# A change to a kernel

A Trainium2 kernel in raw Bass. Each change is traced through the code before it is run; then its result is given, and at the end why.

## The inputs

From the reference program:

~~~python
kernel_name = 'mk_seq_postln_d1_jaxref_r8_d81b5e'
_drawn_inputs = setup_inputs
def setup_inputs(seed: int=0):
    np.random.seed(seed)
    _w = jnp.asarray
    def _L0_attn_setup():
        import jax, jax.numpy as jnp
        import numpy as np
        D_MODEL = 128
        D_STATE = 128
        BATCH = 8
        SEQ = 512
        key = jax.random.key(seed)
        ks = jax.random.split(key, 10)
        s = 0.1
        return {'x': jax.random.normal(ks[0], (BATCH, SEQ, D_MODEL), dtype=jnp.float32), 'Wi': jax.random.normal(ks[1], (D_STATE, D_MODEL), dtype=jnp.float32) * 0.02, 'bi': jnp.zeros((D_STATE,), dtype=jnp.float32), 'Ws': jax.random.normal(ks[2], (D_STATE, D_MODEL), dtype=jnp.float32) * 0.02, 'bs': jnp.zeros((D_STATE,), dtype=jnp.float32), 'Wo': jax.random.normal(ks[3], (D_MODEL, D_STATE), dtype=jnp.float32) * 0.02, 'bo': jnp.zeros((D_MODEL,), dtype=jnp.float32), 'A': jax.random.normal(ks[4], (D_STATE, D_STATE), dtype=jnp.float32) * s, 'B': jax.random.normal(ks[5], (D_STATE, D_STATE), dtype=jnp.float32) * s, 'C': jax.random.normal(ks[6], (D_STATE, D_STATE), dtype=jnp.float32) * s}
    _L0_attn_in = _L0_attn_setup()
    def _L0_ffn_setup():
        import jax, jax.numpy as jnp
        import numpy as np
        DIM = 128
        HIDDEN = 384
        SCALE = 1.0 / 127.0
        def _dequant(w_int, dtype):
            return w_int.astype(dtype) * jnp.asarray(SCALE, dtype)
        key = jax.random.key(seed)
        k_x, k_g, k_u, k_d = jax.random.split(key, 4)
        x = jax.random.normal(k_x, (4, 256, DIM), dtype=jnp.float32)
        w_gate = jax.random.randint(k_g, (HIDDEN, DIM), -127, 128, dtype=jnp.int32)
        w_up = jax.random.randint(k_u, (HIDDEN, DIM), -127, 128, dtype=jnp.int32)
        w_down = jax.random.randint(k_d, (DIM, HIDDEN), -127, 128, dtype=jnp.int32)
        return {'x': x, 'w_gate': w_gate, 'w_up': w_up, 'w_down': w_down}
    _L0_ffn_in = _L0_ffn_setup()
    _d = {'L0_attn_x': _L0_attn_in['x'], 'L0_attn_Wi': _L0_attn_in['Wi'], 'L0_attn_bi': _L0_attn_in['bi'], 'L0_attn_Ws': _L0_attn_in['Ws'], 'L0_attn_bs': _L0_attn_in['bs'], 'L0_attn_Wo': _L0_attn_in['Wo'], 'L0_attn_bo': _L0_attn_in['bo'], 'L0_attn_A': _L0_attn_in['A'], 'L0_attn_B': _L0_attn_in['B'], 'L0_attn_C': _L0_attn_in['C'], 'L0_ffn_w_gate': _L0_ffn_in['w_gate'], 'L0_ffn_w_up': _L0_ffn_in['w_up'], 'L0_ffn_w_down': _L0_ffn_in['w_down']}
    _x0 = _d['L0_attn_x']
    _d['L0_attn_x'] = jax.random.normal(jax.random.fold_in(jax.random.key(seed), 1), (8, 512, 128), dtype=_x0.dtype)
    del _x0
    return _d
def setup_inputs(seed=0):
    import zlib
    import numpy as np
    out = dict(_drawn_inputs(seed))
    spreads = {'L0_attn_bi': (0.0, 0.1), 'L0_attn_bs': (0.0, 0.1), 'L0_attn_bo': (0.0, 0.1)}
    factors = {}
    for name, (base, spread) in spreads.items():
        noise = np.random.default_rng([zlib.crc32(name.encode()), seed]).standard_normal(out[name].shape)
        drawn = base * np.exp(spread * noise) if base else spread * noise
        out[name] = jnp.asarray(drawn.astype(out[name].dtype))
    for name, factor in factors.items():
        out[name] = (out[name] * factor).astype(out[name].dtype)
    return out
~~~

## The kernel

This version passes the check below. Parts that the changes do not touch are left out, as marked.

~~~python
import concourse.bass as bass
from concourse import mybir
from contextlib import ExitStack
BATCH, SEQ, D, HIDDEN = 8, 512, 128, 384
STEPS = 16
BLK = STEPS * BATCH
NBLK = SEQ // STEPS
HT = HIDDEN // D
EPS = 1e-5
SCALE = 1.0 / 127.0
RSQRT_MAGIC = 0x5F3759DF - 0x40000000 - 0x00400000
NEWTON = 3
X_EARLY = 8
X_CHUNKS = [(0, BLK), (BLK, 2 * BLK), (2 * BLK, 4 * BLK), (4 * BLK, X_EARLY * BLK),
            (X_EARLY * BLK, SEQ * BATCH)]
EARLY = 72
LATE = BLK - EARLY
EPS_COLUMN = (D * EPS) ** 0.5
WARM = 512
COLS = 32
HEAD = 40
def post_ln_recurrent_block(nc, x_t, w_chain, w_out, bo_row, w_gate_up, w_down, out):
    fp32, int32 = mybir.dt.float32, mybir.dt.int32
    ALU = mybir.AluOpType
    TANH = mybir.ActivationFunctionType.Tanh
    SQUARE = mybir.ActivationFunctionType.Square
    COPY = mybir.ActivationFunctionType.Copy
    ctx = ExitStack()
    with ctx:
        def sb(name, shape, dt=fp32):
            return ctx.enter_context(nc.sbuf_tensor(name, shape, dt))
        def bank(name):
            return ctx.enter_context(nc.psum_tensor(name, [128, 512], fp32))
        def sem(name):
            return ctx.enter_context(nc.semaphore(name))
        x_sb = sb("x_sb", [D, SEQ * BATCH])
        wc = sb("wc", [D, 4 * D + 2])
        A_T, B_T, Wi, Ws = (wc[:, i * D:(i + 1) * D] for i in range(4))
# ... lines 39 to 47 left out
        AWs_T, BWi_T = prev_x_T[:, 0:D], prev_x_T[:, D:2 * D]
# ... lines 49 to 54 left out
        warm = nc.const_aps.tensor(1.0, [128, 512], mybir.dt.bfloat16)
# ... lines 56 to 81 left out
        last_eps = sb("last_eps", [BLK, 1])
        raw_gate = sb("raw_gate", [D, HT, LATE])
        gate_late, both_late = sb("gate_late", [D, HT, LATE]), sb("both_late", [D, HT, LATE])
        th_late = sb("th_late", [D, HT, LATE])
        gt_early = sb("gt_early", [D, HT, EARLY])
        hid_last = sb("hid_last", [D, HT, BLK])
        pre = [bank("pre_even"), bank("pre_odd")]
        mix_bank = [bank("mix_even"), bank("mix_odd")]
        gate_ps, up_ps, down_ps = (bank(n) for n in ("gate_ps", "up_ps", "down_ps"))
        warm_ps = bank("warm_ps")
        def mix(parity):
            return mix_bank[parity][:, 0:D]
        def x1T(parity):
            return mix_bank[parity][:, D:D + BLK]
        def z(k, i, parity):
            at = i * BATCH
            if isinstance(k, int) and k == 0 and i == 0:
                return mix_bank[0][:, 0:BATCH]
            if isinstance(k, int) and k == 0 and at < HEAD:
                return pre[1][:, at:at + BATCH]
            return pre[parity][:, at:at + BATCH]
        last_sum_T = pre[0][:, 0:BLK]
        late_sum = mix_bank[0][0:LATE, 0:D + 1]
        early_mean = mix_bank[1][0:EARLY, 0:1]
        early_roots = mix_bank[1][:, D:D + EARLY]
        late_roots = mix_bank[1][:, 2 * D:2 * D + LATE]
        late_gate = pre[1][:, 0:HT * LATE]
        late_up = mix_bank[0][:, 2 * D:2 * D + HT * LATE]
        last_down = warm_ps
        bwi_loaded, aws_loaded, wo_loaded, ffn_loaded = sem("bwi_loaded"), sem("aws_loaded"), sem("wo_loaded"), sem("ffn_loaded")
        x_loaded = [sem(f"x_loaded{i}") for i in range(len(X_CHUNKS))]
        consts_ready = sem("consts_ready")
        products = sem("products")
        folded = sem("folded")
        centred = sem("centred")
        weights_ready = sem("weights_ready")
        x_blk_ready = sem("x_blk_ready")
        x_blk_used = sem("x_blk_used")
        z_ready = sem("z_ready")
        h_ready = sem("h_ready")
        mix_ready = sem("mix_ready")
        x1_ready = sem("x1_ready")
        x1T_ready, x1T_copied = sem("x1T_ready"), sem("x1T_copied")
        gate_ready, up_ready = sem("gate_ready"), sem("up_ready")
        th_ready = sem("th_ready")
        hid_ready = sem("hid_ready")
        down_ready = sem("down_ready")
        y_ready = sem("y_ready")
        y_stored = [sem("y_stored_even"), sem("y_stored_odd")]
        dve_step = sem("dve_step")
        var_ready, root_ready = sem("var_ready"), sem("root_ready")
        squares_ready = sem("squares_ready")
        early_squares_ready, early_mean_ready = sem("early_squares_ready"), sem("early_mean_ready")
        sum_T_ready, sum_T_copied = sem("sum_T_ready"), sem("sum_T_copied")
        roots_spread = sem("roots_spread")
        late_gate_ready, raw_copied, gate_scaled = sem("late_gate_ready"), sem("raw_copied"), sem("gate_scaled")
        last_eps_ready = sem("last_eps_ready")
        LAST = NBLK - 1
        block = ctx.enter_context(nc.Block())
        @block.sync
        def _(sp):
# ... lines 143 to 146 left out
            a, b = X_CHUNKS[1]
            sp.dma_start(x_sb[:, a:b], x_t[:, a:b]).then_inc(x_loaded[1], 16)
            sp.dma_start(wo[:], w_out[:, :]).then_inc(wo_loaded, 16)
            sp.dma_start(bo_sb[:], bo_row[:, :]).then_inc(wo_loaded, 16)
# ... lines 151 to 154 left out
            a, b = X_CHUNKS[2]
            sp.dma_start(x_sb[:, a:b], x_t[:, a:b]).then_inc(x_loaded[2], 16)
            sp.wait_ge(h_ready, 19)
            a, b = X_CHUNKS[3]
            sp.dma_start(x_sb[:, a:b], x_t[:, a:b]).then_inc(x_loaded[3], 16)
            def store(k, parity):
                sp.wait_ge(y_ready, k + 2)
                sp.dma_start(out[bass.ds(k * BLK, BLK), :], y[:, parity, :]).then_inc(y_stored[parity], 16)
# ... lines 163 to 166 left out
            a, b = X_CHUNKS[4]
            sp.dma_start(x_sb[:, a:b], x_t[:, a:b]).then_inc(x_loaded[4], 16)
            with nc.sync.Fori(2, NBLK // 2 - 1) as j:
                store(j * 2, 0)
# ... lines 171 to 176 left out
        def _(pool):
# ... lines 178 to 195 left out
            pool.wait_ge(consts_ready, 12)
            def copy_x(k, parity, first=False):
                if not first:
                    pool.wait_ge(x_blk_used, k - 1)
                if first and parity == 0:
                    nc.gpsimd.tensor_copy(x_blk[:, parity, BATCH:BATCH + BLK],
                                          x_sb[:, 0:BLK]).then_inc(x_blk_ready, 1)
                else:
                    nc.gpsimd.tensor_copy(x_blk[:, parity, :],
                                          x_sb[:, bass.ds(k * BLK - BATCH, BATCH + BLK)]
                                          ).then_inc(x_blk_ready, 1)
            pool.wait_ge(x_loaded[0], 16)
            copy_x(0, 0, first=True)
            pool.wait_ge(x_loaded[1], 16)
            copy_x(1, 1, first=True)
            pool.wait_ge(x_loaded[2], 16)
            copy_x(2, 0)
# ... lines 213 to 221 left out
            def power(n, rows, var):
                nc.gpsimd.tensor_tensor(root[0:rows, n:n + 1], var, minus_half[0:rows, :],
                                        ALU.pow).then_inc(root_ready, 1)
# ... lines 225 to 229 left out
            pool.wait_ge(squares_ready, 1)
            power(3, LATE, square_sum[0:LATE, 0, :])
            pool.wait_ge(var_ready, 4)
            power(4, BLK, mean_var[:, 2, 1:2])
            pool.wait_ge(squares_ready, 2)
            power(5, BLK, square_sum[:, 1, :])
        @block.scalar
        def _(act):
            a, b = X_CHUNKS[0]
            act.dma_start(wc[:, 2 * D:3 * D], w_chain[:, 2 * D:3 * D]).then_inc(bwi_loaded, 16)
            act.dma_start(wc[:, 3 * D:4 * D + 2], w_chain[:, 3 * D:4 * D + 2]).then_inc(aws_loaded, 16)
            act.dma_start(x_sb[:, a:b], x_t[:, a:b]).then_inc(x_loaded[0], 16)
            nc.scalar.preload_act_table(TANH)
            def chain_tanh(k, i, parity):
                act.wait_ge(z_ready, k * STEPS + i + 1)
                nc.scalar.activation(h[:, parity, i * BATCH:(i + 1) * BATCH],
                                     z(k, i, parity), TANH).then_inc(h_ready, 1)
            def gate_tanh(k, j):
                act.wait_ge(gate_ready, k + 1)
                nc.scalar.activation(th[:, j, :], gate_ps[:, j * BLK:(j + 1) * BLK], TANH,
                                     scale=0.5).then_inc(th_ready, 1)
            def period(k, parity, ffn=True):
                for i in range(STEPS):
                    chain_tanh(k, i, parity)
                    if ffn and 10 <= i < 10 + HT:
                        gate_tanh(k - 1, i - 10)
# ... lines 256 to 265 left out
            def square_sums(n, rows, v):
                nc.scalar.activation(squares[0:rows, n, :], v, SQUARE, scale=D ** -0.5,
                                     accum_out=square_sum[0:rows, n, :]).then_inc(squares_ready, 1)
            act.wait_ge(gate_ready, LAST + 1)
            nc.scalar.activation(th[:, :, 0:EARLY], gate_ps[:, 0:HT * BLK].rearrange(
                "p (j n) -> p j n", j=HT)[:, :, 0:EARLY], TANH, scale=0.5).then_inc(th_ready, 1)
            act.wait_ge(mix_ready, LAST + 1)
            square_sums(0, LATE, late_sum)
            act.wait_ge(late_gate_ready, 1)
            nc.scalar.activation(raw_gate[:], late_gate.rearrange("p (j n) -> p j n", j=HT),
                                 COPY).then_inc(raw_copied, 1)
            act.wait_ge(gate_scaled, 1)
            nc.scalar.activation(th_late[:, 0, :], gate_late[:, 0, :], TANH, scale=0.5).then_inc(th_ready, 1)
            act.wait_ge(gate_scaled, 2)
            nc.scalar.activation(th_late[:, 1:HT, :], gate_late[:, 1:HT, :], TANH, scale=0.5).then_inc(th_ready, 1)
            act.wait_ge(down_ready, LAST + 1)
            square_sums(1, BLK, last_down[:, 0:D + 1])
        @block.tensor
        def _(pe):
            def mm(out, lhsT, rhs, start, stop):
                for c in range(0, D, COLS):
                    last = nc.tensor.matmul(out[c:c + COLS, :], lhsT[:, c:c + COLS], rhs,
                                            start=start, stop=stop, skip_group_check=True)
                return last
            def chain_step(k, i, parity):
                at = i * BATCH
                rhs = h[:, parity, at - BATCH:at] if i else h[:, 1 - parity, BLK - BATCH:BLK]
                pe.wait_ge(h_ready, k * STEPS + i)
                mm(z(k, i, parity), A_T, rhs, start=False,
                   stop=True).then_inc(z_ready, 1)
            def pre_x(k, parity):
                pe.wait_ge(x_blk_ready, k + 1)
                mm(pre[parity][:, 0:BLK], BWi_T, x_blk[:, parity, BATCH:BATCH + BLK],
                   start=True, stop=False)
            def pre_prev_x(parity):
                mm(pre[parity][:, 0:BLK], AWs_T, x_blk[:, parity, 0:BLK], start=False, stop=False)
            def pre_bias(parity):
                mm(pre[parity][:, 0:BLK], ident[:], z_wide[:], start=False, stop=True)
            def keep_warm(columns):
                mm(warm_ps[:, 0:columns], warm[:, 0:128], warm[:, 0:columns], start=True, stop=True)
            def mm_rows(out, lhsT, rhs, rows, start, stop, first=0):
                for c in range(first, rows, COLS):
                    d = min(c + COLS, rows)
                    last = nc.tensor.matmul(out[c:d, :], lhsT[:, c:d], rhs,
                                            start=start, stop=stop, skip_group_check=True)
                return last
            def mm_halves(out, lhsT, rhs, start, stop):
                for c in range(0, D, D // 2):
                    last = nc.tensor.matmul(out[c:c + D // 2, :], lhsT[:, c:c + D // 2], rhs,
                                            start=start, stop=stop, skip_group_check=True)
                return last
            def mix_bias(parity):
                mm(mix(parity), row0[:], out_bias[:, 0:D], start=True, stop=False)
            def mix_x(parity):
                mm(mix(parity), x_blk[:, parity, BATCH:BATCH + BLK], mix_x_T[:], start=False,
                   stop=False).then_inc(x_blk_used, 1)
            def mix_h(parity):
                mm(mix(parity), h[:, parity, :], WoC_T[:], start=False,
                   stop=True).then_inc(mix_ready, 1)
            def turn_x1(k, parity):
                pe.wait_ge(x1_ready, k + 1)
                mm(x1T(parity), x1[:, parity, :], ident[:], start=True,
                   stop=True).then_inc(x1T_ready, 1)
            def gate(k, j):
                pe.wait_ge(x1T_copied, k + 1)
                last = mm(gate_ps[:, j * BLK:(j + 1) * BLK], wgu[:, j * D:(j + 1) * D], x1_T[:],
                          start=True, stop=True)
                if j == HT - 1:
                    last.then_inc(gate_ready, 1)
            def up(j):
                last = mm(up_ps[:, j * BLK:(j + 1) * BLK], wgu[:, HIDDEN + j * D:HIDDEN + (j + 1) * D],
                          x1_T[:], start=True, stop=True)
                if j == HT - 1:
                    last.then_inc(up_ready, 1)
            def residual(k):
                pe.wait_ge(y_ready, k + 1)
                mm(down_ps[:, 0:D], x1_T[:], ident[:], start=True, stop=False)
            def down(k, j):
                pe.wait_ge(hid_ready, k + 1)
                if isinstance(k, int) and k == 0 and j == 0:
                    pe.wait_ge(weights_ready, 2)
                last = mm(down_ps[:, 0:D], hid[:, j, :], wd[:, j * D:(j + 1) * D],
                          start=False, stop=(j == HT - 1))
                if j == HT - 1:
                    last.then_inc(down_ready, 1)
            def period(k, parity, down_job=True):
                for i in range(STEPS):
                    chain_step(k, i, parity)
                    if not down_job and 1 <= i < 5:
                        keep_warm(WARM)
                    if i == 0:
                        mix_h(1 - parity)
# ... lines 358 to 367 left out
                    if i == 8:
                        if not down_job:
                            pe.wait_ge(weights_ready, 1)
                        gate(k - 1, 0)
                        gate(k - 1, 1)
                    if i == 9:
                        gate(k - 1, 2)
                    if 10 <= i < 10 + HT:
                        up(i - 10)
                    if i == 13:
                        pre_bias(1 - parity)
                    if i == 14:
                        mix_bias(parity)
                    if i == 15:
                        mix_x(parity)
            for columns in (496, 496, 496, 496, 496, 288):
                keep_warm(columns)
            pe.wait_ge(bwi_loaded, 32)
            mm(gate_ps[:, 0:D], Wi, B_T, start=True, stop=True).then_inc(products, 1)
            pe.wait_ge(aws_loaded, 32)
            mm(up_ps[:, 0:D], Ws, A_T, start=True, stop=True).then_inc(products, 1)
            mm(z(0, 0, 0), B_T, bi_head[:, 0:BATCH], start=True, stop=False)
            pe.wait_ge(folded, 1)
            pe.wait_ge(x_loaded[0], 16)
            mm(z(0, 0, 0), BWi_T, x_sb[:, 0:BATCH], start=False, stop=True).then_inc(z_ready, 1)
            mm(pre[1][:, BATCH:HEAD], BWi_T, x_sb[:, BATCH:HEAD], start=True, stop=False)
            mm(pre[1][:, BATCH:HEAD], B_T, bi_head, start=False, stop=False)
            mm(pre[1][:, BATCH:HEAD], A_T, bs_head, start=False, stop=False)
            pe.wait_ge(folded, 2)
            mm(pre[1][:, BATCH:HEAD], AWs_T, x_sb[:, 0:HEAD - BATCH], start=False, stop=True)
            for i in range(1, STEPS):
                chain_step(0, i, 0)
                if i in (3, 8, 10, 13):
                    keep_warm(WARM)
                if i == 1:
                    mm(pre[0][:, HEAD:BLK], BWi_T, x_sb[:, HEAD:BLK], start=True, stop=False)
                    mm(down_ps[:, 0:1], A_T, bs_col, start=True, stop=False)
                    mm(down_ps[:, 0:1], B_T, bi_col, start=False, stop=True).then_inc(products, 1)
                if i == 2:
                    mm(pre[0][:, HEAD:BLK], AWs_T, x_sb[:, HEAD - BATCH:BLK - BATCH], start=False,
                       stop=False)
                if i == 4:
                    pe.wait_ge(folded, 3)
                    mm(pre[0][:, HEAD:BLK], ident[:], z_wide[:, HEAD:BLK], start=False, stop=True)
                if i == 5:
                    pre_x(1, 1)
                if i == 6:
                    pre_prev_x(1)
                if i == 7:
                    pre_bias(1)
                if i == 9:
                    pe.wait_ge(centred, 1)
                    mm(gate_ps[:, 0:D], C, Wo_T, start=True, stop=True).then_inc(products, 1)
                if i == 11:
                    pe.wait_ge(folded, 4)
                    mm(up_ps[:, 0:D], Ws, WoC_T[:], start=True, stop=True).then_inc(products, 1)
                if i == 12:
                    nc.tensor.matmul(down_ps[0:1, 0:D], bs_col, WoC_T[:], start=True, stop=True,
                                     skip_group_check=True).then_inc(products, 1)
                if i == 14:
                    pe.wait_ge(folded, 6)
                    mix_bias(0)
                if i == 15:
                    mix_x(0)
            period(1, 1, down_job=False)
            period(2, 0)
            with nc.tensor.Fori(1, NBLK // 2 - 1) as j:
                period(j * 2 + 1, 1)
                period(j * 2 + 2, 0)
            x_last = x_blk[:, 1, BATCH:BATCH + BLK]
            late_x = x_last[:, EARLY:BLK]
            early_h, late_h = h[:, 1, 0:EARLY], h[:, 1, EARLY:BLK]
            done = BLK - BATCH
            def early(out, weights, j, product):
                return product(out[:, j * BLK:j * BLK + EARLY], weights, x1_last[:, 0:EARLY],
                               start=True, stop=True)
            def late(out, weights, j):
                return mm_halves(out[:, j * LATE:(j + 1) * LATE], weights, x1_last[:, EARLY:BLK],
                                 start=True, stop=True)
            def spread_roots(out, n, rows, product):
                return product(out, root[:, n:n + 1].to_broadcast([BLK, D]), ident[:, 0:rows],
                               start=True, stop=True)
            gate_w = [wgu[:, j * D:(j + 1) * D] for j in range(HT)]
            up_w = [wgu[:, HIDDEN + j * D:HIDDEN + (j + 1) * D] for j in range(HT)]
            for i in range(STEPS):
                chain_step(LAST, i, 1)
# ... lines 454 to 473 left out
                if i == 10:
                    up(1)
                    mm_rows(late_sum, row0[:], out_bias[:], LATE, start=True, stop=False)
                if i == 11:
                    pe.wait_ge(early_squares_ready, 1)
                    mm_rows(early_mean, early_squares, mean_col[:], EARLY, start=True,
                            stop=True).then_inc(early_mean_ready, 1)
                    up(2)
                if i == 12:
                    mm_rows(late_sum[:, 0:D], late_x, mix_x_T[:], LATE, start=False, stop=False)
                if i == 13:
                    pe.wait_ge(root_ready, 3)
                    spread_roots(early_roots, 2, EARLY, mm).then_inc(roots_spread, 1)
                if i == 14:
                    residual(LAST - 1)
                    mm_rows(late_sum[:, 0:D], late_h, WoC_T[:], COLS, start=False, stop=True)
                if i == 15:
                    pe.wait_ge(x1T_copied, LAST + 1)
                    for j in range(HT):
                        last = early(gate_ps, gate_w[j], j, mm)
                    last.then_inc(gate_ready, 1)
                    mm(last_sum_T[:, EARLY:done], WoC_T[:], h[:, 1, EARLY:done], start=False, stop=True)
            pe.wait_ge(h_ready, SEQ)
            mm_rows(late_sum[:, 0:D], late_h, WoC_T[:], LATE, start=False, stop=True,
                    first=COLS).then_inc(mix_ready, 1)
            mm(last_sum_T[:, done:BLK], WoC_T[:], h[:, 1, done:BLK], start=False,
               stop=True).then_inc(sum_T_ready, 1)
            pe.wait_ge(hid_ready, LAST)
            for j in range(HT):
                last = early(up_ps, up_w[j], j, mm_halves)
            last.then_inc(up_ready, 1)
            pe.wait_ge(sum_T_copied, 1)
            for j in range(HT):
                last = late(late_gate, gate_w[j], j)
            last.then_inc(late_gate_ready, 1)
            pe.wait_ge(squares_ready, 1)
            for j in range(HT):
                last = late(late_up, up_w[j], j)
            last.then_inc(up_ready, 1)
            pe.wait_ge(root_ready, 4)
            spread_roots(late_roots, 3, LATE, mm_halves).then_inc(roots_spread, 1)
            pe.wait_ge(last_eps_ready, 1)
            mm_halves(last_down[:, D:D + 1], late_last, last_eps[:], start=True, stop=True)
            mm_halves(last_down[:, 0:D], x1_last, ident, start=True, stop=False)
            for j in range(HT):
                last = mm(down_ps[:, 0:D], hid[:, j, :], wd[:, j * D:(j + 1) * D],
                          start=False, stop=(j == HT - 1))
            last.then_inc(down_ready, 1)
            for j in range(HT):
                pe.wait_ge(hid_ready, LAST + 2 + min(j, 1))
                last = mm(last_down[:, 0:D], hid_last[:, j, :], wd[:, j * D:(j + 1) * D],
                          start=False, stop=(j == HT - 1))
            last.then_inc(down_ready, 1)
        @block.vector
        def _(dve):
            class Counter:
                at = 0
            def signal(ins):
                Counter.at = Counter.at + 1
                ins.then_inc(dve_step, 1)
                return Counter.at
            def scratch(n):
                return mv[:, n, 0:1], mv[:, n, 1:2], rs[:, n, 0:1], rs[:, n, 1:2], rs[:, n, 3:4]
            def root_pair(n):
                return rs[:, n, 1:3]
            def ln_stats(v, n):
                return signal(nc.vector.bn_stats(stats[:, n, :], v))
            def ln_moments(n, before):
                dve.wait_ge(dve_step, before)
                if not isinstance(before, int):
                    nc.vector.nop(nofuse=True)
                return signal(nc.vector.bn_aggr(mv[:, n, :], stats[:, n, :]))
            def ln_half(n, before):
                mean, var, nh, r, t = scratch(n)
                dve.wait_ge(dve_step, before)
                return signal(nc.vector.tensor_scalar(nh, var, EPS, -0.5, ALU.add, ALU.mult))
            def ln_guess(n, before):
                mean, var, nh, r, t = scratch(n)
                dve.wait_ge(dve_step, before)
                return signal(nc.vector.tensor_scalar(r.bitcast(int32), nh.bitcast(int32), -0.5,
                                                      float(RSQRT_MAGIC), ALU.mult, ALU.add))
            def ln_first(n, before):
                mean, var, nh, r, t = scratch(n)
                dve.wait_ge(dve_step, before)
                signal(nc.vector.scalar_tensor_tensor(out=t, in0=r, scalar=nh, in1=r,
                                                      op0=ALU.mult, op1=ALU.mult))
                return signal(nc.vector.tensor_tensor(rs[:, n, 2:3], nh, r, ALU.mult))
            def ln_square(n, before):
                mean, var, nh, r, t = scratch(n)
                dve.wait_ge(dve_step, before)
                return signal(nc.vector.tensor_tensor(t, rs[:, n, 2:3], r, ALU.mult))
            def ln_improve_pair(n, before):
                mean, var, nh, r, t = scratch(n)
                dve.wait_ge(dve_step, before)
                return signal(nc.vector.scalar_tensor_tensor(
                    out=root_pair(n), in0=t.to_broadcast([BLK, 2]), scalar=1.5, in1=root_pair(n),
                    op0=ALU.add, op1=ALU.mult))
            def ln_improve(n, before):
                mean, var, nh, r, t = scratch(n)
                dve.wait_ge(dve_step, before)
                return signal(nc.vector.scalar_tensor_tensor(out=r, in0=t, scalar=1.5, in1=r,
                                                             op0=ALU.add, op1=ALU.mult))
            def ln_out(dst, v, n, before, done):
                mean, var, nh, r, t = scratch(n)
                dve.wait_ge(dve_step, before)
                nc.vector.tensor_scalar(dst, v, mean, r, ALU.subtract, ALU.mult).then_inc(done, 1)
            def ln_root(n, at):
                at = ln_first(n, ln_guess(n, ln_half(n, ln_moments(n, at))))
                at = ln_improve_pair(n, at)
                at = ln_improve_pair(n, ln_square(n, at))
                return ln_improve(n, ln_square(n, at))
            assert NEWTON == 3
            LN_OPS = 5 + 2 * NEWTON
            def norm1(k, parity):
                dve.wait_ge(mix_ready, k + 1)
                v = mix(parity)
                ln_out(x1[:, parity, :], v, 0, ln_root(0, ln_stats(v, 0)), x1_ready)
            def copy_x1T(k, parity):
                dve.wait_ge(x1T_ready, k + 1)
                nc.vector.tensor_copy(x1_T[:], x1T(parity)).then_inc(x1T_copied, 1)
            def tiles(ps):
                return ps[:, 0:HT * BLK].rearrange("p (j n) -> p j n", j=HT)
            def gated_tiles(k):
                dve.wait_ge(th_ready, HT * (k + 1))
                return signal(nc.vector.scalar_tensor_tensor(
                    out=gt[:], in0=th[:], scalar=1.0, in1=tiles(gate_ps), op0=ALU.add, op1=ALU.mult))
            def hidden_tiles(k, gated):
                dve.wait_ge(dve_step, gated)
                dve.wait_ge(up_ready, k + 1)
                nc.vector.tensor_tensor(hid[:], gt[:], tiles(up_ps), ALU.mult).then_inc(hid_ready, 1)
            def hidden(k):
                hidden_tiles(k, gated_tiles(k))
            def norm2(k, parity, stored=None, down_ps=down_ps):
                dve.wait_ge(down_ready, k + 1)
                v = down_ps[:, 0:D]
                root = ln_root(1, ln_stats(v, 1))
                if stored is not None:
                    dve.wait_ge(y_stored[parity], stored * 16)
                ln_out(y[:, parity, :], v, 1, root, y_ready)
            dve.wait_ge(products, 1)
            nc.vector.tensor_copy(BWi_T, gate_ps[:, 0:D]).then_inc(folded, 1)
            dve.wait_ge(products, 2)
            nc.vector.tensor_copy(AWs_T, up_ps[:, 0:D]).then_inc(folded, 1)
            dve.wait_ge(products, 3)
            z_copied = signal(nc.vector.tensor_copy(z_col[:], down_ps[:, 0:1]))
            dve.wait_ge(consts_ready, 12)
            dve.wait_ge(dve_step, z_copied)
            nc.vector.tensor_scalar(z_wide[:], ones[:], z_col[:], None, ALU.mult).then_inc(folded, 1)
            dve.sem_inc(y_ready, 1)
            def column_sum(total, v):
                return signal(nc.vector.tensor_reduce(total, v, mybir.AxisListType.X, ALU.add))
            def without_mean(v, total, before):
                dve.wait_ge(dve_step, before)
                return nc.vector.scalar_tensor_tensor(out=v, in0=total.to_broadcast(list(v.shape)),
                                                      scalar=-1.0 / D, in1=v, op0=ALU.mult, op1=ALU.add)
            dve.wait_ge(wo_loaded, 32)
            at = column_sum(wo_sum[:], Wo_T)
            bo_at = column_sum(bo_sum[:], bo_sb[:])
            without_mean(Wo_T, wo_sum[:], at).then_inc(centred, 1)
            bo_centred = signal(without_mean(bo_sb[:], bo_sum[:], bo_at))
            dve.wait_ge(products, 4)
            nc.vector.tensor_copy(WoC_T[:], gate_ps[:, 0:D]).then_inc(folded, 1)
            dve.wait_ge(products, 5)
            nc.vector.scalar_tensor_tensor(out=mix_x_T[:], in0=ident[:], scalar=-1.0 / D,
                                           in1=up_ps[:, 0:D], op0=ALU.add, op1=ALU.add).then_inc(folded, 1)
            dve.wait_ge(products, 6)
            dve.wait_ge(dve_step, bo_centred)
            nc.vector.tensor_tensor(out_bias[0:1, 0:D], bo_sb[:], down_ps[0:1, 0:D],
                                    ALU.add).then_inc(folded, 1)
            dve.wait_ge(ffn_loaded, 32)
            nc.vector.tensor_scalar(wgu[:], wgu_int[:], SCALE, None, ALU.mult).then_inc(weights_ready, 1)
            wd_scaled = signal(nc.vector.tensor_scalar(wd[:], wd_int[:], SCALE, 0.5, ALU.mult, ALU.mult))
            wd_tiles = wd[:].rearrange("p (j n) -> p j n", j=HT)
            norm1(0, 0)
            copy_x1T(0, 0)
            dve.wait_ge(dve_step, wd_scaled)
            without_mean(wd_tiles, wd_sum[:], column_sum(wd_sum[:], wd_tiles)).then_inc(weights_ready, 1)
            hidden(0)
# ... lines 652 to 661 left out
            def period(k, parity, stored):
                norm1(k - 1, 1 - parity)
                copy_x1T(k - 1, 1 - parity)
                norm2(k - 2, parity, stored)
                hidden(k - 1)
# ... lines 667 to 672 left out
            def last_stats(n, rows, v):
                at = signal(nc.vector.bn_stats(stats_eps[0:rows, n, 0:6], v))
                dve.wait_ge(dve_step, at)
                nc.vector.bn_aggr(mean_var[0:rows, n, :], stats_eps[0:rows, n, :]).then_inc(var_ready, 1)
            def times_root(dst, v, n):
                dve.wait_ge(root_ready, n + 1)
                return nc.vector.tensor_tensor(dst, v, root[:, n:n + 1].to_broadcast([BLK, D]), ALU.mult)
# ... lines 680 to 682 left out
            dve.wait_ge(down_ready, LAST - 1)
            last_stats(1, BLK, down_ps[:, 0:D])
            copy_x1T(LAST - 1, 0)
            dve.wait_ge(y_stored[1], 16 * (NBLK // 2 - 2))
            nc.vector.nop(nofuse=True)
            times_root(y[:, 1, :], down_ps[:, 0:D], 1).then_inc(y_ready, 1)
            dve.wait_ge(sum_T_ready, 1)
            early_sum = signal(nc.vector.tensor_copy(sum_T[:], last_sum_T[:, 0:EARLY]))
            dve.wait_ge(dve_step, early_sum)
            nc.vector.tensor_tensor(early_squares[:], sum_T[:], sum_T[:], ALU.mult).then_inc(early_squares_ready, 1)
            dve.wait_ge(early_mean_ready, 1)
            nc.vector.tensor_scalar(early_var[:], early_mean, EPS, None, ALU.add).then_inc(var_ready, 1)
# ... lines 695 to 697 left out
            nc.vector.tensor_tensor(x1_last[:, 0:EARLY], sum_T[:], early_roots,
                                    ALU.mult).then_inc(x1T_copied, 1)
            hidden_tiles(LAST - 1, gated)
            dve.wait_ge(sum_T_ready, 2)
            nc.vector.tensor_copy(x1_last[:, EARLY:BLK], last_sum_T[:, EARLY:BLK]).then_inc(sum_T_copied, 1)
            dve.wait_ge(th_ready, HT * LAST + 1)
            gated = signal(nc.vector.scalar_tensor_tensor(
                out=gt_early[:], in0=th[:, :, 0:EARLY], scalar=1.0, in1=tiles(gate_ps)[:, :, 0:EARLY],
                op0=ALU.add, op1=ALU.mult))
            dve.wait_ge(dve_step, gated)
            dve.wait_ge(up_ready, LAST + 1)
            nc.vector.tensor_tensor(hid_last[:, :, 0:EARLY], gt_early[:], tiles(up_ps)[:, :, 0:EARLY],
                                    ALU.mult).then_inc(hid_ready, 1)
            dve.wait_ge(root_ready, 4)
            nc.vector.scalar_tensor_tensor(out=last_eps[0:LATE, :], in0=square_sum[0:LATE, 0, :],
                                           scalar=EPS_COLUMN, in1=root[0:LATE, 3:4], op0=ALU.mult,
                                           op1=ALU.mult).then_inc(last_eps_ready, 1)
            dve.wait_ge(raw_copied, 1)
            nc.vector.nop(nofuse=True)
            dve.wait_ge(up_ready, LAST + 2)
            nc.vector.nop(nofuse=True)
            dve.wait_ge(roots_spread, 2)
            late_up_tiles = late_up.rearrange("p (j n) -> p j n", j=HT)
            parts = (slice(0, 1), slice(1, HT))
            for p in parts:
                roots = late_roots.unsqueeze(1).to_broadcast([D, p.stop - p.start, LATE])
                nc.vector.tensor_tensor(gate_late[:, p, :], raw_gate[:, p, :], roots,
                                        ALU.mult).then_inc(gate_scaled, 1)
            both = []
            for n, p in enumerate(parts):
                dve.wait_ge(gate_scaled, n + 1)
                both.append(signal(nc.vector.tensor_tensor(both_late[:, p, :], gate_late[:, p, :],
                                                           late_up_tiles[:, p, :], ALU.mult)))
            for n, p in enumerate(parts):
                dve.wait_ge(dve_step, both[n])
                nc.vector.nop(nofuse=True)
                dve.wait_ge(th_ready, HT * LAST + 2 + n)
                nc.vector.scalar_tensor_tensor(out=hid_last[:, p, EARLY:BLK], in0=th_late[:, p, :], scalar=1.0,
                                               in1=both_late[:, p, :], op0=ALU.add,
                                               op1=ALU.mult).then_inc(hid_ready, 1)
            dve.wait_ge(down_ready, LAST)
            last_stats(2, BLK, down_ps[:, 0:D])
            dve.wait_ge(y_stored[0], 16 * (NBLK // 2 - 1))
            nc.vector.nop(nofuse=True)
            times_root(y[:, 0, :], down_ps[:, 0:D], 4).then_inc(y_ready, 1)
            dve.wait_ge(y_stored[1], 16 * (NBLK // 2 - 1))
            nc.vector.nop(nofuse=True)
            times_root(y[:, 1, :], last_down[:, 0:D], 5).then_inc(y_ready, 1)
def kernel(L0_attn_x, L0_attn_Wi, L0_attn_bi, L0_attn_Ws, L0_attn_bs, L0_attn_Wo, L0_attn_bo,
# ... lines 747 to 751 left out
    arrays = {
        "x_t": np.ascontiguousarray(np.transpose(L0_attn_x, (2, 1, 0))).reshape(D, SEQ * BATCH),
        "w_chain": cat([np.transpose(L0_attn_A), np.transpose(L0_attn_B), L0_attn_Wi, L0_attn_Ws,
                        np.reshape(L0_attn_bs, (D, 1)), np.reshape(L0_attn_bi, (D, 1))], axis=1),
# ... lines 756 to 762 left out
    ins = [nc.dram_tensor(n, a.shape, mybir.dt.from_np(a.dtype), kind="ExternalInput").ap()
           for n, a in arrays.items()]
    out = nc.dram_tensor("out", (SEQ * BATCH, D), mybir.dt.float32, kind="ExternalOutput").ap()
    post_ln_recurrent_block(nc, *ins, out)
    r = run_bass_kernel_spmd(nc, [arrays], core_ids=[0])
    rows = r.results[0]["out"]
    return np.ascontiguousarray(np.transpose(np.reshape(rows, (SEQ, BATCH, D)), (1, 0, 2)))
~~~

## The check

Each version is built for the chip and then run in the instruction-level simulator with its race detector on. The run must end, and the outputs must be finite and agree with the reference within bounds. A version can fail by a data race, a semaphore race, a deadlock, NaN or inf, wrong values, a read of memory that it has not written, or a refusal by the build. The simulator fills memory that was never written with NaN and refuses most reads of bytes that still belong to an earlier tile.

## Change 1, to the kernel above

~~~diff
--- before.py
+++ after.py
@@ -108,9 +108,15 @@
         late_gate = pre[1][:, 0:HT * LATE]
         late_up = mix_bank[0][:, 2 * D:2 * D + HT * LATE]
         last_down = warm_ps
+        def bwi_half(n):
+            return (gate_ps, down_ps)[n][:, 0:D // 2]
+        def aws_half(n):
+            return (up_ps, mix_bank[1])[n][:, 0:D // 2]
         bwi_loaded, aws_loaded, wo_loaded, ffn_loaded = sem("bwi_loaded"), sem("aws_loaded"), sem("wo_loaded"), sem("ffn_loaded")
         x_loaded = [sem(f"x_loaded{i}") for i in range(len(X_CHUNKS))]
         consts_ready = sem("consts_ready")
+        bwi_product, aws_product = sem("bwi_product"), sem("aws_product")
+        bwi_folded, aws_folded = sem("bwi_folded"), sem("aws_folded")
         products = sem("products")
         folded = sem("folded")
         centred = sem("centred")
@@ -240,6 +246,8 @@
             act.dma_start(wc[:, 3 * D:4 * D + 2], w_chain[:, 3 * D:4 * D + 2]).then_inc(aws_loaded, 16)
             act.dma_start(x_sb[:, a:b], x_t[:, a:b]).then_inc(x_loaded[0], 16)
             nc.scalar.preload_act_table(TANH)
+            act.wait_ge(aws_product, 1)
+            nc.scalar.activation(AWs_T[:, 0:D // 2], aws_half(0), COPY).then_inc(aws_folded, 1)
             def chain_tanh(k, i, parity):
                 act.wait_ge(z_ready, k * STEPS + i + 1)
                 nc.scalar.activation(h[:, parity, i * BATCH:(i + 1) * BATCH],
@@ -303,6 +311,9 @@
                 mm(pre[parity][:, 0:BLK], ident[:], z_wide[:], start=False, stop=True)
             def keep_warm(columns):
                 mm(warm_ps[:, 0:columns], warm[:, 0:128], warm[:, 0:columns], start=True, stop=True)
+            def keep_warm_whole(columns):
+                nc.tensor.matmul(warm_ps[:, 0:columns], warm[:, 0:128], warm[:, 0:columns], start=True,
+                                 stop=True, skip_group_check=True)
             def mm_rows(out, lhsT, rhs, rows, start, stop, first=0):
                 for c in range(first, rows, COLS):
                     d = min(c + COLS, rows)
@@ -380,20 +391,27 @@
                         mix_bias(parity)
                     if i == 15:
                         mix_x(parity)
-            for columns in (496, 496, 496, 496, 496, 288):
-                keep_warm(columns)
+            for _ in range(5):
+                keep_warm_whole(496)
+            keep_warm(288)
+            half = [slice(0, D // 2), slice(D // 2, D)]
             pe.wait_ge(bwi_loaded, 32)
-            mm(gate_ps[:, 0:D], Wi, B_T, start=True, stop=True).then_inc(products, 1)
+            for n in range(2):
+                mm(bwi_half(n), Wi, B_T[:, half[n]], start=True, stop=True).then_inc(bwi_product, 1)
             pe.wait_ge(aws_loaded, 32)
-            mm(up_ps[:, 0:D], Ws, A_T, start=True, stop=True).then_inc(products, 1)
+            for n in range(2):
+                mm(aws_half(n), Ws, A_T[:, half[n]], start=True, stop=True).then_inc(aws_product, 1)
             mm(z(0, 0, 0), B_T, bi_head[:, 0:BATCH], start=True, stop=False)
-            pe.wait_ge(folded, 1)
             pe.wait_ge(x_loaded[0], 16)
-            mm(z(0, 0, 0), BWi_T, x_sb[:, 0:BATCH], start=False, stop=True).then_inc(z_ready, 1)
+            for n in range(2):
+                pe.wait_ge(bwi_folded, n + 1)
+                last = mm_rows(z(0, 0, 0), BWi_T, x_sb[:, 0:BATCH], (n + 1) * D // 2, start=False, stop=True,
+                               first=n * D // 2)
+            last.then_inc(z_ready, 1)
             mm(pre[1][:, BATCH:HEAD], BWi_T, x_sb[:, BATCH:HEAD], start=True, stop=False)
             mm(pre[1][:, BATCH:HEAD], B_T, bi_head, start=False, stop=False)
             mm(pre[1][:, BATCH:HEAD], A_T, bs_head, start=False, stop=False)
-            pe.wait_ge(folded, 2)
+            pe.wait_ge(aws_folded, 2)
             mm(pre[1][:, BATCH:HEAD], AWs_T, x_sb[:, 0:HEAD - BATCH], start=False, stop=True)
             for i in range(1, STEPS):
                 chain_step(0, i, 0)
@@ -407,7 +425,7 @@
                     mm(pre[0][:, HEAD:BLK], AWs_T, x_sb[:, HEAD - BATCH:BLK - BATCH], start=False,
                        stop=False)
                 if i == 4:
-                    pe.wait_ge(folded, 3)
+                    pe.wait_ge(folded, 1)
                     mm(pre[0][:, HEAD:BLK], ident[:], z_wide[:, HEAD:BLK], start=False, stop=True)
                 if i == 5:
                     pre_x(1, 1)
@@ -419,13 +437,13 @@
                     pe.wait_ge(centred, 1)
                     mm(gate_ps[:, 0:D], C, Wo_T, start=True, stop=True).then_inc(products, 1)
                 if i == 11:
-                    pe.wait_ge(folded, 4)
+                    pe.wait_ge(folded, 2)
                     mm(up_ps[:, 0:D], Ws, WoC_T[:], start=True, stop=True).then_inc(products, 1)
                 if i == 12:
                     nc.tensor.matmul(down_ps[0:1, 0:D], bs_col, WoC_T[:], start=True, stop=True,
                                      skip_group_check=True).then_inc(products, 1)
                 if i == 14:
-                    pe.wait_ge(folded, 6)
+                    pe.wait_ge(folded, 4)
                     mix_bias(0)
                 if i == 15:
                     mix_x(0)
@@ -507,11 +525,11 @@
                 last = late(late_gate, gate_w[j], j)
             last.then_inc(late_gate_ready, 1)
             pe.wait_ge(squares_ready, 1)
-            for j in range(HT):
-                last = late(late_up, up_w[j], j)
-            last.then_inc(up_ready, 1)
+            late(late_up, up_w[0], 0).then_inc(up_ready, 1)
+            late(late_up, up_w[1], 1)
             pe.wait_ge(root_ready, 4)
             spread_roots(late_roots, 3, LATE, mm_halves).then_inc(roots_spread, 1)
+            late(late_up, up_w[2], 2).then_inc(up_ready, 1)
             pe.wait_ge(last_eps_ready, 1)
             mm_halves(last_down[:, D:D + 1], late_last, last_eps[:], start=True, stop=True)
             mm_halves(last_down[:, 0:D], x1_last, ident, start=True, stop=False)
@@ -610,11 +628,12 @@
                 if stored is not None:
                     dve.wait_ge(y_stored[parity], stored * 16)
                 ln_out(y[:, parity, :], v, 1, root, y_ready)
+            for n in range(2):
+                dve.wait_ge(bwi_product, n + 1)
+                nc.vector.tensor_copy(BWi_T[:, n * D // 2:(n + 1) * D // 2], bwi_half(n)).then_inc(bwi_folded, 1)
+            dve.wait_ge(aws_product, 2)
+            nc.vector.tensor_copy(AWs_T[:, D // 2:D], aws_half(1)).then_inc(aws_folded, 1)
             dve.wait_ge(products, 1)
-            nc.vector.tensor_copy(BWi_T, gate_ps[:, 0:D]).then_inc(folded, 1)
-            dve.wait_ge(products, 2)
-            nc.vector.tensor_copy(AWs_T, up_ps[:, 0:D]).then_inc(folded, 1)
-            dve.wait_ge(products, 3)
             z_copied = signal(nc.vector.tensor_copy(z_col[:], down_ps[:, 0:1]))
             dve.wait_ge(consts_ready, 12)
             dve.wait_ge(dve_step, z_copied)
@@ -631,12 +650,12 @@
             bo_at = column_sum(bo_sum[:], bo_sb[:])
             without_mean(Wo_T, wo_sum[:], at).then_inc(centred, 1)
             bo_centred = signal(without_mean(bo_sb[:], bo_sum[:], bo_at))
-            dve.wait_ge(products, 4)
+            dve.wait_ge(products, 2)
             nc.vector.tensor_copy(WoC_T[:], gate_ps[:, 0:D]).then_inc(folded, 1)
-            dve.wait_ge(products, 5)
+            dve.wait_ge(products, 3)
             nc.vector.scalar_tensor_tensor(out=mix_x_T[:], in0=ident[:], scalar=-1.0 / D,
                                            in1=up_ps[:, 0:D], op0=ALU.add, op1=ALU.add).then_inc(folded, 1)
-            dve.wait_ge(products, 6)
+            dve.wait_ge(products, 4)
             dve.wait_ge(dve_step, bo_centred)
             nc.vector.tensor_tensor(out_bias[0:1, 0:D], bo_sb[:], down_ps[0:1, 0:D],
                                     ALU.add).then_inc(folded, 1)
@@ -725,6 +744,9 @@
                                         ALU.mult).then_inc(gate_scaled, 1)
             both = []
             for n, p in enumerate(parts):
+                if n:
+                    dve.wait_ge(up_ready, LAST + 3)
+                    nc.vector.nop(nofuse=True)
                 dve.wait_ge(gate_scaled, n + 1)
                 both.append(signal(nc.vector.tensor_tensor(both_late[:, p, :], gate_late[:, p, :],
                                                            late_up_tiles[:, p, :], ALU.mult)))
~~~

### Trace

**Step 1. The diff, hunk by hunk.**
- Names: `bwi_half(n)` is columns 0:64 of `gate_ps` or `down_ps`. `aws_half(n)` is columns 0:64 of `up_ps` or `mix_bank[1]`. Semaphores `bwi_product`, `aws_product`, `bwi_folded` and `aws_folded` are new.
- Scalar: a COPY of `aws_half(0)` into `AWs_T[:, 0:64]` comes before the first tanh.
- Tensor, start: five whole-array warm matmuls; the two products in halves; z(0,0,0) in two row halves.
- Tensor, waits on `folded`: 3, 4, 6 become 1, 2, 4.
- Tensor, tail: `late_up` tile 0 increments `up_ready`; tile 1 follows; then the roots are spread; tile 2 increments `up_ready` again.
- Vector: three half copies; `products` waits 3..6 become 1..4; the second `both_late` product gets a wait for `up_ready` at LAST + 3.

**Step 2. Do the halves compute the same product?** `mm(bwi_half(n), Wi, B_T[:, half[n]], ...)` gives columns 0:64 and 64:128 of Wi.T @ B_T. The copies go to `BWi_T[:, n * D // 2:(n + 1) * D // 2]`, which is 0:64 and 64:128. The AWs halves go to 0:64 (Scalar) and 64:128 (Vector). All columns of both have a writer, and no bytes are written twice.

**Step 3. Banks at the start.** Vector reads `gate_ps` after `bwi_product` 1 while Tensor writes `down_ps`: two banks. Scalar reads `up_ps` after `aws_product` 1 while Tensor writes `mix_bank[1]`, then z(0,0,0) in `mix_bank[0]`, then `pre[1]`. Every one is a separate bank.

Could `down_ps[:, 0:1]` be rewritten at i = 1 under the Vector copy of `bwi_half(1)`? Tensor has passed `pe.wait_ge(bwi_folded, n + 1)` with n = 1, so that copy is complete. `up_ps` at i = 11 and `mix_bank[1]` at i = 14 of `period(1, 1)` come after `pe.wait_ge(aws_folded, 2)`. `gate_ps` at i = 9 comes after `bwi_folded` 1.

**Step 4. z(0,0,0).** n = 0 calls `mm_rows` with rows 64, first 0: quadrants 0 and 32, weights BWi_T columns 0:64. n = 1 uses rows 128, first 64. The bias matmul with start=True touched all four quadrants, columns 0:8, and nothing else cleared `mix_bank[0]`, so both halves accumulate. `last` is the quadrant-96 matmul; the Trainium skill (TensorE) states that matmuls complete in program order, so one `z_ready` increment covers all four.

**Step 5. Semaphore counts.** `bwi_product` reaches 2, incremented by Tensor alone. `aws_folded` gets one increment from Scalar and one from Vector; its only wait is for 2, the full total, so which comes first does not matter. `products` is now: 1 z_col, 2 gate, 3 up, 4 down. `folded` is: 1 z_wide, 2 WoC_T, 3 mix_x_T, 4 out_bias. Waits 1, 2, 4 on Tensor and 1..4 on Vector match. Any wait on these in left-out Pool or Sync lines cannot be judged.

**Step 6. Can the start deadlock?** Scalar waits for `aws_product` 1 after issuing its DMAs. Tensor needs `aws_loaded` 32 and no tanh for that. Vector's `aws_product` 2 follows directly. No cycle exists. COPY from PSUM to SBUF in fp32 is legal for Scalar, and the kernel already uses COPY under the same table.

**Step 7. Warm matmuls.** [128, 128] weights and 496 columns in `warm_ps` are 1984 bytes, inside one 2 KiB bank. The result is read by nobody before `last_down` starts afresh.

**Step 8. Tail, counts.** `up_ready` is LAST after the normal tiles and LAST + 1 after the early part. It is now LAST + 2 after `late(late_up, up_w[0], 0)` and LAST + 3 after tile 2. Both late increments come from Tensor in order, so neither wait is ambiguous. Tile 2 needs `root_ready` 4 only, which depends on `squares_ready` 1, so Vector's wait for LAST + 3 is reachable.

**Step 9. Tail, bytes.** `late_up` is `mix_bank[0][:, 256:424]`, LATE = 56. Tile 0 is columns 256:312, tile 1 312:368, tile 2 368:424. Vector's first `both_late` reads tile 0, written before LAST + 2. The second reads tiles 1 and 2, after LAST + 3. Every read value is already written, so the numbers would be right by bytes.

**Step 10. Tail, banks.** What orders the first `both_late` against tile 2? Tensor runs:
- `spread_roots(late_roots, 3, LATE, mm_halves).then_inc(roots_spread, 1)` into `mix_bank[1]`;
- `late(late_up, up_w[2], 2).then_inc(up_ready, 1)` into `mix_bank[0]`, all four quadrants, with no wait between.

Vector passes `up_ready` LAST + 2 and `roots_spread` 2, both signalled before tile 2 starts. It then issues two `gate_late` products reading `mix_bank[1]`, which tile 2 does not touch. After that comes `both_late[:, 0:1, :]`, reading `late_up_tiles[:, 0:1, :]` in `mix_bank[0]`. Its only added gate is `gate_scaled` 1, Vector's own increment. The new wait stands under `if n:`, so n = 0 skips it.

The read and write are therefore unordered, on one bank and on the same quadrants. The Trainium skill's PSUM page says that a TensorE write beside a VectorE read of one bank and quadrant collides even at disjoint columns, and that guards go by bank and quadrant, not by address.

**Step 11. Does an older wait cover it?** In the earlier version all three tiles preceded `up_ready` LAST + 2, so the read was ordered. `last_eps_ready`, `hid_ready` and `th_ready` do not help: none is signalled by Tensor after tile 2 and awaited by Vector before this read. The two `gate_late` products only delay Vector; time is not an order. Elsewhere banks are kept apart by waits: `squares_ready` 1 holds `late_up` off Scalar's read of `late_sum`, and `early_squares_ready` holds the i = 15 write in `pre[0]` off Vector's read.

**Step 12. Remaining places.** `late_roots` is complete before `roots_spread` 2. The later `last_down` and `down_ps` matmuls use other banks than the late products.

**Step 13. Forecast.** The start of the kernel, its counts and its banks hold. The one fault is Vector's first `both_late` read of `mix_bank[0]` against Tensor's tile 2 write to the same bank. The missing order exists on every schedule, while actual overlap depends on timing. The likely report is a PSUM bank conflict as a data race; a pass remains possible if the detector judges by bytes or by real overlap in time.

Verdict before the run: it fails with a data race (chance of passing: 27 in 100).

### Result

The version failed with a data race.

~~~text
PsumBankConflict: PSUM bank conflict (core 0): DVE READ(mix_even) and the earlier PE WRITE(mix_even) both use PSUM bank 2, partitions 0-31, and nothing orders them: the earlier instruction is PE instruction #4314 and engine DVE is only synchronized with PE instructions through #4313.
Prior Instruction I-1660 :  PE Matmult out=[dt.float32@mix_even_set+368:[[512, 64], [1, 56]]] in=[dt.float32@x1_last_set+72:[[128, 128], [1, 56]], dt.float32@wgu_set+640:[[768, 128], [1, 64]]] start_tensor_calc=True stop_tensor_calc=True tile_size=(128, 64) tile_position=(0, 0) 
Current Instruction I-2187 : DVE TensorTensor wait:S[gate_scaled]>=1 out=[dt.float32@both_late_set:[[168, 128], [1, 56]]] in=[dt.float32@gate_late_set:[[168, 128], [1, 56]], dt.float32@mix_even_set+256:[[512, 128], [1, 56]]] op=AluOpType.mult  update:S[dve_step]++1
~~~

## Trying a fix

Step 10 found this fault. I-1660 is tile 2's first matmul into `mix_even` at 368. I-2187 reads from 256 behind only `gate_scaled` 1, with PE known through #4313. The wait for `up_ready` LAST + 3 must precede both `both_late` products.

~~~diff
--- before.py
+++ after.py
@@ -744,8 +744,7 @@
                                         ALU.mult).then_inc(gate_scaled, 1)
             both = []
+            dve.wait_ge(up_ready, LAST + 3)
+            nc.vector.nop(nofuse=True)
             for n, p in enumerate(parts):
-                if n:
-                    dve.wait_ge(up_ready, LAST + 3)
-                    nc.vector.nop(nofuse=True)
                 dve.wait_ge(gate_scaled, n + 1)
                 both.append(signal(nc.vector.tensor_tensor(both_late[:, p, :], gate_late[:, p, :],
~~~

Both products now follow tile 2's last matmul, while the two `gate_late` products may still run beside it on another bank. Tile 2 waits for `root_ready` 4 and no later Vector result, so no cycle forms. The count LAST + 3 is reached by Tensor alone. Later Tensor writes go to `warm_ps` and `down_ps`. The remaining risk is a fault after this read that the stopped run hid. Chance of passing: 94 in 100.

The patched version passed the check.

The run reported no conflict between the first product and tile 2, and no later fault; the patched version was not run on a chip. The patch cures the fault: it removes the overlap of the first product with tile 2, which is not allowed on one bank and the same quadrants.

"Behind only `gate_scaled` 1" is false: `up_ready` LAST + 2 and `roots_spread` 2 were passed too. "Must" is too strong: a Tensor wait before tile 2, for that product's completion, would also order them.

## Why change 1 failed

The deciding rule is that two engines must be ordered per PSUM bank and 32-partition quadrant, whatever the bytes. It comes from the PSUM page of the Trainium skill, and the message applies it. Before the change, all three tiles preceded the increment that Vector awaited. A chip can meet the fault when the accesses overlap: that page gives `PSUM_COLLISION` and wrong read data.

The trace in hindsight. The forecast of a failure was right, by the right cause. Step 10 decided it, and step 11 ruled out an older wait.

Step 10 has one false phrase: "both signalled before tile 2 starts". `roots_spread` 2 fires when the last spread matmul completes, and the TensorE page lets the next matmul's fill overlap that drain. True is that neither signal covers tile 2. The finding stands.

The result settles step 13's doubt: the checker judges two engines' accesses to PSUM by bank and partitions and by missing order, not by bytes. The left-out Pool and Sync lines of step 5 stay unjudged by the failure, though the patched version passed with that start code.

To carry over. When a group of matmuls into one PSUM bank is split so that a reader can start after the first, check that every later write to that bank, on a 32-partition quadrant that the reader also touches, is ordered with that read, even at disjoint columns.
